# A change to a kernel

A Trainium2 kernel in raw Bass. Each change is traced through the code before it is run; then its result is given, and at the end why.

## The inputs

From the reference program:

~~~python
kernel_name = 'mk_adaln_d1_jaxref_r8_f7d8bc'
~~~

The reference program's inputs, by name, type and shape:

~~~text
L0_attn_x: float32 [16, 512, 128]
L0_attn_Win: float32 [128, 256]
L0_attn_bin_: float32 [256]
L0_attn_Bp: float32 [256, 16]
L0_attn_Cp: float32 [16, 256]
L0_attn_Dp: float32 [256]
L0_attn_Wout: float32 [256, 128]
L0_attn_bout: float32 [128]
L0_ffn_Wr: float32 [128, 8]
L0_ffn_br: float32 [8]
L0_ffn_W1: float32 [8, 128, 512]
L0_ffn_b1: float32 [8, 512]
L0_ffn_g1: float32 [8, 512]
L0_ffn_be1: float32 [8, 512]
L0_ffn_W2: float32 [8, 512, 128]
L0_ffn_b2: float32 [8, 128]
L0_ffn_g2: float32 [8, 128]
L0_ffn_be2: float32 [8, 128]
L0_c: float32 [16, 128]
L0_wmod: float32 [128, 768]
~~~

## The kernel

This version passes the check below. Parts that the changes do not touch are left out, as marked.

~~~python
from contextlib import ExitStack
import concourse.bass as bass
from concourse import mybir
def adaln_ssm_moe_kernel(nc, x_in, win_in, bin_in, bp_in, cp_in, dp_in, wout_in, bout_in, wr_in, br_in,
                         w1_in, b1_in, g1_in, be1_in, w2_in, b2_in, g2_in, be2_in, c_in, wmod_in, out):
    F32, F32R, BF16 = mybir.dt.float32, mybir.dt.float32r, mybir.dt.bfloat16
    I32, U32 = mybir.dt.int32, mybir.dt.uint32
    ALU = mybir.AluOpType
    ACT = mybir.ActivationFunctionType
    AX = mybir.AxisListType.X
    B, L, D = x_in.shape
    P = 128
    J = L // P
# ... lines 14 to 17 left out
    E, _, F = w1_in.shape
# ... lines 19 to 23 left out
    EXPERT_TILES = TOPK * NT + E - 1
    SPARE = E * REGION
    NSPARE = EXPERT_TILES - TOPK * NT
    TAGS = 2
    ROW = TAGS + D
    TOKEN, EXPERT, H = slice(0, 1), slice(1, 2), slice(TAGS, TAGS + D)
    LOGITS = slice(TAGS + D, TAGS + D + E)
    NOWHERE = 65536.0
    ROUND1_BATCHES = 4
    GROUP_ENDS = (ROUND1_BATCHES, 7, 10, 13, 14, 15, 16)
# ... lines 34 to 45 left out
    with ExitStack() as ctx:
# ... lines 47 to 50 left out
        bank = [ctx.enter_context(nc.psum_tensor(f"bank{n}", [P, 512], F32)) for n in range(8)]
# ... lines 52 to 96 left out
        WIDE = P + E
        ident_wr = sb("ident_wr", [P, WIDE])
        ident, wr = ident_wr[:, 0:P], ident_wr[:, P:WIDE]
        before = sb("before", [P, P], BF16)
        ones = sb("ones", [P, P], BF16)
# ... lines 102 to 130 left out
        h2T = [sb(f"h2T_{q}", [P, L]) for q in range(2)]
        RING = 6
        rows_ring = sb("rows_ring", [P, RING, J, TAGS + WIDE])
        rows = [rows_ring[:, k, :, :] for k in range(RING)]
        last_rows = rows_ring[:, RING - 1, :, :].rearrange("p j r -> p (j r)")
        cp = last_rows[0:NS, 0:DI]
        g1r, be1r = [last_rows[0:E * CF, DI + n * P:DI + (n + 1) * P] for n in range(2)]
        offs = rows_ring[:, RING - 2, 0, 0:P].bitcast(I32)
# ... lines 139 to 142 left out
        hots = [sb(f"hots_{q}", [P, J + 1, E], BF16) for q in range(2)]
        region = sb("region", [P, E], BF16)
        placed = [sb(f"placed_{q}", [P, J, TOPK, E]) for q in range(2)]
        slot = [sb(f"slot_{k}", [P, J, TOPK], I32) for k in range(RING)]
        GROUPS = len(GROUP_ENDS)
        EE = GROUPS * E
        cnt = sb("cnt", [P, EE])
        cnt_i = sb("cnt_i", [P, GROUPS, E], I32)
# ... lines 151 to 167 left out
        tile_e = sb("tile_e", [P, EXPERT_TILES])
        experts = sb("experts", [P, EXPERT_TILES], I32)
        tile_row = sb("tile_row", [P, EXPERT_TILES], I32)
        hrow = [sb(f"hrow_{n}", [P, ROW])[:] for n in range(SLOTS)]
        DEPTH = 3
        h3hi = [sb(f"h3hi_{q}", [P, P], F32R)[:] for q in range(DEPTH)]
        h3lo = [sb(f"h3lo_{q}", [P, P], F32R)[:] for q in range(DEPTH)]
        r = [t[:] for t in h1T] + [decay[:]]
        rT = [t[:] for t in h2T] + [third_rT[:].bitcast(F32)]
        stf = [sb(f"stf_{q}", [P, 6]) for q in range(2)]
        mve = [sb(f"mve_{q}", [P, 2, 2]) for q in range(2)]
        sde = [sb(f"sde_{q}", [P, 2]) for q in range(2)]
        rse = [sb(f"rse_{q}", [P, 2]) for q in range(2)]
        v0 = [wmod[:, n * D:(n + 1) * D] for n in range(2)]
        v = [sb(f"v_{q}", [P, D]) for q in range(2)]
        sty = [sb(f"sty_{q}", [P, 6]) for q in range(2)]
        vg = [sb(f"vg_{q}", [P, D]) for q in range(2)]
        VS = 8
        vs = [wmod[:, (2 + n) * D:(3 + n) * D] for n in range(4)] + [win[:, n * D:(n + 1) * D] for n in range(2)] + [sb(f"vs_{n}", [P, D])[:] for n in range(6, VS)]
        second_gains = [t[0:E, :] for t in vs[VS - 2:]]
        TARGETS = 32
        target = [sb(f"target_{n}", [P, 1], I32) for n in range(TARGETS)]
        gate = sb("gate", [P, TOPK, NT])
        ACC = slice(WIDE, WIDE + J * E)
        COUNTS = slice(WIDE + J * E, WIDE + J * E + E)
# ... lines 193 to 199 stand in the diff
        EARLY = EXPERT_TILES // 8 + 1 - EARLY_TURN
        FIRST_COMBINED, LAST_PIECE = 53, EXPERT_TILES + 1
        GB_PARTS = 4
# ... lines 203 to 209 stand in the diff
            return FIRST_COMBINED + (b * J + j) * (LAST_PIECE - FIRST_COMBINED) // (EARLY * J - 1)
        def pieces_at(i):
            return [(b, j) for b in range(EARLY) for j in range(J) if piece_tile(b, j) == i]
        assert all(tiles_for(b) + 14 <= piece_tile(b, 0) for b in range(EARLY))
        WIDE_UNTIL = 32
        xi_flat = [t[:].rearrange("p c l -> p (c l)") for t in xi]
        y += [xi_flat[0][:, n * D:(n + 1) * D] for n in range(RESULTS)]
        mix_flat = mixT_both[:].rearrange("p q l -> p (q l)")
        shift_rows = [shifts[:, n, :] for n in range(SLOTS)]
        shift_rows += [of[:, n * 3 * D:(n + 1) * 3 * D] for of in (xi_flat[1], mix_flat) for n in range(2)]
        shift_rows += [scan[0][:, 0:3 * D], scan[1][:, 0:3 * D], spare_gb[0][:, 0:3 * D], spare_gb[1][:, 0:3 * D].bitcast(F32)]
        def ring(i):
            return i % (2 * SLOTS) if i < WIDE_UNTIL else i % SLOTS
        def result_count(i):
            return 16 * (i // RESULTS + 1)
        def shift_lane(i):
            return ring(i) // 2 if i < WIDE_UNTIL else ring(i)
        def shift_uses(i):
            until = i // 2 * 2 + 2 if i < WIDE_UNTIL else i + 1
            return sum(shift_lane(m) == shift_lane(i) for m in range(until))
        def last_user(i):
            return max((m for m in range(i) if ring(m) == ring(i)), default=None)
        early01 = [t[:].rearrange("p c l -> p (c l)").rearrange("p (j k) -> p j k", j=J) for t in xi]
        early_gb = [t[:, :].rearrange("p (j d) -> p j d", j=J) for t in scan]
        idle_rows = rows_ring[:].rearrange("p k j r -> p (k j r)")
# ... lines 235 to 266 left out
        (x1_ready, n2_ready, t2_done, h2T_ready, back_done, rows_ready, logit_ready, best_ready,
         besti_ready, hot_ready, hots_ready, carry_ready, rank_done, placed_ready, slot_ready,
         ids_ready) = [sem(n) for n in (
             "x1_ready", "n2_ready", "t2_done", "h2T_ready", "back_done", "rows_ready", "logit_ready",
# ... lines 271 to 276 left out
        ROW_LANES = 6
        rows_stored = [sem(f"row_group_stored{m}") for m in range(ROW_LANES)]
        sums_done, sums_copied, sums_stored, sums_loaded, w2_ready = (
            sem("sums_done"), sem("sums_copied"), sem("sums_stored"), sem("sums_loaded"), sem("w2_ready"))
        count_done, counts_ready, table_step, spread_ready, spread_done, table_ready, padding_stored = (
            sem("count_done"), sem("counts_ready"), sem("table_step"), sem("spread_ready"), sem("spread_done"),
            sem("table_ready"), sem("padding_stored"))
        hrow_loaded = [sem(f"hrow_loaded{n}") for n in range(SLOTS)]
        (t3_done, h3hi_ready, h3lo_ready, h_done, r_ready, tr_done, rT_ready, y_done, stf_ready, v0_ready, v_ready, sty_ready,
         vg_ready, vs_ready, y_ready, target_ready) = [sem(n) for n in (
             "t3_done", "h3hi_ready", "h3lo_ready", "h_done", "r_ready", "tr_done", "rT_ready", "y_done", "stf_ready", "v0_ready",
# ... lines 288 to 301 left out
        def on(i, n):
            return not isinstance(i, int) or 0 <= i < n
# ... lines 304 to 314 left out
        def row_groups(batches, m):
            return 16 * len(range(m, batches * J * TOPK, ROW_LANES))
        def norms(s):
            return slice(0 if on(s - 3, EXPERT_TILES) else 1, 2 if on(s - 6, EXPERT_TILES) else 1)
        def run(step, first):
            for s in range(first, LAST1 + 1):
                step(s, s % 2, s // 2, s % RING)
# ... lines 322 to 329 left out
        def _(sp):
# ... lines 331 to 402 left out
            def rows_of_batches(count):
                for m in range(ROW_LANES):
                    sp.wait_ge(rows_stored[m], row_groups(count, m))
# ... lines 406 to 417 left out
            def load_next(i):
                if i % AT_ONCE == 0:
                    load_row_numbers(i)
                sp.wait_ge(t3_done, i + 1 - SLOTS)
# ... lines 422 to 429 left out
            def store_padding(e):
                if e == 0:
                    sp.wait_ge(counts_ready, 1)
                if e % AT_ONCE == 0:
                    _, values = nc.values_load_multi_w_load_instructions(
                        cnt_i[0:1, GROUPS - 1, e:e + AT_ONCE], engines=(mybir.EngineType.SP,), min_val=0, max_val=T)
# ... lines 436 to 513 left out
        def _(pool):
# ... lines 515 to 518 left out
            nc.gpsimd.memset(ones[:], 1.0).then_inc(pool_consts, 1)
            pool.wait_ge(dve_setup, SETUP_PADDING)
            nc.gpsimd.memset(b2_rows, 0.0).then_inc(b2_zeroed, 1)
            def rows_of(b):
                pool.wait_ge(rows_ready, b + 1)
# ... lines 524 to 526 left out
            def store_rows(q, n, g):
                if g >= ROW_LANES:
                    pool.wait_ge(rows_stored[g % ROW_LANES], 16 * (g // ROW_LANES))
                    pool.nop(nofuse=True)
                nc.gpsimd.indirect_dma_start(
                    out=rows_d, out_offset=bass.IndirectOffsetOnAxis(ap=slot[q][:, n // TOPK, n % TOPK:n % TOPK + 1], axis=0),
                    in_=rows[q][:, n // TOPK, 0:ROW], in_offset=None).then_inc(rows_stored[g % ROW_LANES], 16)
            sent = [0]
            def store_next(count):
                for n in range(sent[0], sent[0] + count):
                    store_rows(n // (J * TOPK) % RING, n % (J * TOPK), n)
# ... lines 538 to 614 left out
        @block.scalar
        def _(act):
            act.wait_ge(c_loaded, 16)
            nc.scalar.activation(c_act[:], c_sb[:], ACT.Silu).then_inc(act_setup, 1)
            act.wait_ge(dve_setup, SETUP_PADDING)
            for e in range(E):
                ins = nc.scalar.activation(b1_parts[:, e, :], padding[:, TAGS:TAGS + 1].broadcast_to([P, F]), ACT.Copy)
            ins.then_inc(act_setup, 1)
            def split_b1():
                act.wait_ge(gains_loaded, 80)
                act.wait_ge(dve_setup, SETUP_PADDING)
                nc.scalar.activation(b1hi, b1f[:], ACT.Copy).then_inc(act_setup, 1)
                nc.scalar.activation(onesr[:], onesf[:], ACT.Copy).then_inc(act_setup, 1)
            def normalise(b, dst, x_tiles, rs_, nm_, pieces):
                for j in pieces:
                    ins = nc.scalar.activation(dst[:, j:j + 1, :], X[:, bass.ds(b * J + j, 1), :], ACT.Identity,
                                               bias=nm_[:, x_tiles + j:x_tiles + j + 1],
                                               scale=rs_[:, x_tiles + j:x_tiles + j + 1])
                return ins
            def high_part(i, of):
                act.wait_ge(t3_done, i + 1)
                nc.scalar.activation(h3hi[i % DEPTH], of, ACT.Copy).then_inc(h3hi_ready, 1)
            def hidden(i):
                act.wait_ge(h_done, i + 1)
                nc.scalar.activation(r[i % DEPTH], bank[1 + i % 2][:], ACT.Relu).then_inc(r_ready, 1)
# ... lines 640 to 646 stand in the diff
                    act.wait_ge(xi1_done, s + 1)
                    nc.scalar.activation(xi[q][:, 1, :], bank[2][:], ACT.Silu, bias=bcol[:, 1:2]).then_inc(xi1_ready, 1)
                if on(s - 2, B):
# ... lines 650 to 660 stand in the diff
                        normalise(s + 1, n1[1 - q], 0, rs12[:, s, :], nm12[:, s, :], range(J)).then_inc(n1_ready, 1)
                    else:
                        normalise(s + 1, n1[1 - q], J, rs[1 - q], nm[1 - q], range(J)).then_inc(n1_ready, 1)
                if on(s - SPLIT_FROM, E):
                    if s == SPLIT_FROM:
                        act.wait_ge(w1_loaded, 16 * (E // W1E))
                    part = slice(s - SPLIT_FROM, s - SPLIT_FROM + 1)
                    nc.scalar.activation(W1hi[:, part, :], w1_raw[:, part, :], ACT.Copy).then_inc(w1hi_ready, 1)
                if isinstance(s, int) and s == -1:
                    act.wait_ge(dve_setup, SETUP_MOD)
                if on(s + 1, B):
                    act.wait_ge(t1_done, s + 2)
                    nc.scalar.activation(h1T[1 - q][:], bank[0][:], ACT.Identity, bias=mod[:, 0, bass.ds(s + 1, 1)],
                                         scale=mod[:, 1, bass.ds(s + 1, 1)]).then_inc(h1T_ready, 1)
# ... lines 675 to 688 stand in the diff
                                         scale=mod[:, 2, bass.ds(s, 1)]).then_inc(mix_ready, 1)
                if on(s - 1, B):
                    normalise(s - 1, n2[1 - q], 0, rs[q], nm[q], range(J // 2, J)).then_inc(n2_ready, 1)
# ... lines 692 to 699 stand in the diff
                nc.scalar.activation(root_of_eps[:], eps[:], ACT.Sqrt)
            def early_y0g(b, j):
                if b == 0 and j == 0:
                    act.wait_ge(gates_ready, 1)
                if j == 0:
                    act.wait_ge(early_loaded[b % 2], b // 2 * 16 + 16)
                    if b >= 2:
                        act.wait_ge(early_sum_ready, (b - 1) * J)
                nc.scalar.activation(y0g[b % 2][:, j, :], early01[b % 2][:, j, 0:D], ACT.Copy,
                                     scale=gate[:, 0, b * J + j:b * J + j + 1]).then_inc(early_y0g_ready, 1)
            def late_y0g(b, groups):
                if groups[0] == 0:
                    act.wait_ge(late_loaded[b], 16)
                for j in groups:
                    nc.scalar.activation(late01[b][:, j, 0:D], late01[b][:, j, 0:D], ACT.Copy,
                                         scale=gate[:, 0, b * J + j:b * J + j + 1]).then_inc(early_y0g_ready, 1)
# ... lines 716 to 722 stand in the diff
                    hidden(s - 1)
                if on(s - 3, EXPERT_TILES) and s >= EXPERT_TILES:
                    hidden_turned(s - 3)
                if on(s - 5, EXPERT_TILES):
                    act.wait_ge(v0_ready, s - 4)
# ... lines 728 to 734 stand in the diff
                    act.wait_ge(rse_ready, s - 4)
                    if on(s - 8 - VS, EXPERT_TILES):
                        act.wait_ge(y_ready, s - 7 - VS)
                    nc.scalar.activation(vs[(s - 8) % VS], vg[q][:], ACT.Copy, scale=rse[q][:, 1:2]).then_inc(vs_ready, 1)
                if on(s - 3, EXPERT_TILES) or on(s - 6, EXPERT_TILES):
                    both = norms(s)
                    act.wait_ge(mve_ready, s - 2)
                    nc.scalar.activation(sde[q][:, both], mve[q][:, both, 1], ACT.Sqrt, bias=eps[:]).then_inc(sde_ready, 1)
                for b, j in pieces_at(s):
                    early_y0g(b, j)
                if s == EXPERT_TILES + 3:
                    late_y0g(EARLY, range(HALF))
                if s == EXPERT_TILES + 4:
                    late_y0g(EARLY, range(HALF, J))
            run_tiles(expert_step)
            def write_late(b):
                act.wait_ge(late_total_done, b - TURNED + 1)
                nc.scalar.activation(X[:, tiles(b), :], late_total[b], ACT.Copy).then_inc(late_out_ready, 1)
            def late_y1g(b):
                for j in range(J):
                    ins = nc.scalar.activation(late01[b][:, j, D:2 * D], late01[b][:, j, D:2 * D], ACT.Copy,
                                               scale=gate[:, 1, b * J + j:b * J + j + 1])
                ins.then_inc(late_y1g_ready, 1)
            late_y0g(12, range(J))
            for b in sums_in_banks:
# ... lines 760 to 769 left out
        def _(dve):
# ... lines 771 to 783 left out
            vec.memset(hots[0][:, J, :], 0.0)
# ... lines 785 to 844 left out
            def round1_table(s, m):
# ... lines 846 to 849 left out
                    dve.wait_ge(placed_ready, ROUND1_BATCHES + 1)
                else:
                    after_table_steps()
                if n == 0:
                    table_step_done(vec.tensor_scalar(nt_i[:, 0:E], cnt_i[:, 0, :], P.bit_length() - 1, None, ALU.logical_shift_right))
                if n == 1:
                    table_step_done(vec.tensor_copy(nt_f[:, 0:E], nt_i[:, 0:E]))
                if n == 2:
                    vec.tensor_copy(full[:, E:2 * E], nt_f[:, 0:E])
                    table_step_done(vec.tensor_scalar(jump[:, 0:E], nt_f[:, 0:E], -float(P), float(REGION), ALU.mult, ALU.add))
                if n == 3:
                    ends_of(E)
                if n == 4:
                    passed(E)
                if n == 5:
                    own_sums(E)
                if n == 6:
                    own_first_row()
                if n == 7:
                    spread_out()
                if n == 8:
                    table_step_done(vec.scalar_tensor_tensor(hop[:, 0:E], full[:, E:2 * E], float(ROUND1), ends[:, 0:E], ALU.add, ALU.subtract))
                if n == 9:
                    table_step_done(vec.scalar_tensor_tensor(full[:, 0:E], hop[:, 0:E], 0.0, full[:, E:2 * E], ALU.max, ALU.min))
            def round2_table(n):
                if n == 0:
                    dve.wait_ge(count_done, 1)
                    vec.tensor_copy(cnt_i[:, GROUPS - 1, :], bank[5][:, 0:E]).then_inc(counts_ready, 1)
                if n == 1:
                    dve.wait_ge(counts_ready, 1)
                if n > 1:
                    after_table_steps()
                if n == 1:
                    table_step_done(vec.tensor_scalar(cnt[:], cnt_i[:].rearrange("p g e -> p (g e)"), float(P - 1), None, ALU.add))
                if n == 2:
                    table_step_done(vec.tensor_copy(nt_i[:], cnt[:]))
                if n == 3:
                    table_step_done(vec.tensor_scalar(nt_i[:], nt_i[:], P.bit_length() - 1, None, ALU.logical_shift_right))
                if n == 4:
                    table_step_done(vec.tensor_copy(full[:, E:E + EE], nt_i[:]))
                if n == 5:
                    vec.tensor_tensor(nt_f[:], full[:, E:E + EE], full[:, 0:EE], ALU.subtract)
                    table_step_done(vec.scalar_tensor_tensor(
                        begin_row[:, 0:EE].rearrange("p (g e) -> p g e", e=E), full[:, 0:EE].rearrange("p (g e) -> p g e", e=E), float(P),
                        base_e[:].rearrange("p (o e) -> p o e", o=1).broadcast_to([P, GROUPS, E]), ALU.mult, ALU.add))
                if n == 6:
                    table_step_done(vec.tensor_tensor(step_of[:], begin_row[:, 1:EE + 1], begin_row[:, 0:EE], ALU.subtract))
                if n == 7:
                    ends_of(EE)
                    table_step_done(vec.scalar_tensor_tensor(jump[:], nt_f[:], -float(P), step_of[:], ALU.mult, ALU.add))
                if n == 8:
                    passed(EE)
                if n == 9:
                    own_sums(EE)
                if n == 10:
# ... lines 905 to 944 left out
                table_link(vec.tensor_tensor(sq_, rs_, rs_, ALU.mult))
                table_link(vec.scalar_tensor_tensor(hv_, sq_, -0.5 * 0.375 ** 3, ve_, ALU.mult, ALU.mult))
                table_link(vec.scalar_tensor_tensor(rs_, hv_, 1.5 * 0.375, rs_, ALU.add, ALU.mult))
                vec.scalar_tensor_tensor(nm_, mv[b % 2][:, J:2 * J, 0], -1.0, rs_, ALU.mult, ALU.mult).then_inc(nm_ready, 1)
            def scale_w2(s, m):
                n = (s - W2_FROM) * W2_PIECES + m
                if 0 <= n < E * CF:
                    if n == 0:
                        dve.wait_ge(sums_loaded, 16)
                    ins = vec.scalar_tensor_tensor(W2[:, n:n + 1, :], W2[:, n:n + 1, :], g1T[:, n:n + 1],
                                                   means[:, n // CF:n // CF + 1, :], ALU.mult, ALU.subtract)
                    if m == W2_PIECES - 1 or n == E * CF - 1:
                        ins.then_inc(w2_ready, 1)
            def copy_sums(half):
                part = slice(half * E // 2, (half + 1) * E // 2)
                dve.wait_ge(sums_done, half + 1)
                dve.wait_ge(b2_loaded, 16)
                vec.tensor_tensor(w2_sums[:, part, :], bank[4][0:2, :].rearrange("k (e d) -> k e d", d=D),
                                  b2_rows[:, part, :], ALU.add).then_inc(sums_copied, 1)
            def low_part(i, of):
                dve.wait_ge(h3hi_ready, i + 1)
                vec.tensor_tensor(h3lo[i % DEPTH], of, h3hi[i % DEPTH], ALU.subtract).then_inc(h3lo_ready, 1)
            def hidden_stats(i):
                dve.wait_ge(r_ready, i + 1)
# ... lines 969 to 979 stand in the diff
                following = on(s + 3, B) and s >= 1
                root = s + 1 if s >= 1 else 1
                k3 = (k - 3) % RING
                any_norm = on(a, B) or on(b, B)
# ... lines 984 to 989 stand in the diff
                    first_norm(3)
                    gains_setup()
                if on(s - SPLIT_FROM - 1, E):
                    part = slice(s - SPLIT_FROM - 1, s - SPLIT_FROM)
                    dve.wait_ge(w1hi_ready, s - SPLIT_FROM)
                    vec.tensor_tensor(W1lo[:, part, :], w1_raw[:, part, :], W1hi[:, part, :], ALU.subtract).then_inc(w1lo_ready, 1)
                if s == SUMS_FROM + E // 2:
                    copy_sums(0)
                if s == SUMS_FROM + E:
                    copy_sums(1)
                if on(c, B):
                    dve.wait_ge(rows_ready, c + 1)
                    vec.tensor_tensor(logit[p][:], rows[k3][:, :, LOGITS],
                                      br[:].rearrange("p (o e) -> p o e", o=1).broadcast_to([P, J, E]),
                                      ALU.add).then_inc(logit_ready, 1)
                scale_w2(s, 0)
                round1_table(s, 0)
                if on(c, B):
                    dve.wait_ge(logit_ready, c + 1)
                    dve.nop(nofuse=True)
                    for j in range(J):
                        ins = vec.max(best[:, c * J + j, :], logit[p][:, j, :])
                    ins.then_inc(best_ready, 1)
                scale_w2(s, 1)
# ... lines 1014 to 1022 left out
                if on(c, B):
# ... lines 1024 to 1028 left out
                    vec.tensor_copy(rows[k3][:, :, 0], token[:, tiles(c)])
                    dve.wait_ge(hot_ready, c + 1)
                    vec.tensor_tensor(hots[p][:, 0:J, :], hot[p][:, :, 0, :], hot[p][:, :, 1, :], ALU.add).then_inc(hots_ready, 1)
                if on(a, B):
                    xa = X[:, tiles(a), :]
                    dve.wait_ge(mix_done, s)
                    vec.tensor_tensor(xa, xa, bank[5][:].rearrange("p (j d) -> p j d", j=J), ALU.add).then_inc(x1_ready, 1)
                if on(c, B):
                    vec.tensor_copy(rows[k3][:, :, 1], besti[p][:, :, 0]).then_inc(ids_ready, 1)
                if on(a, B):
                    dve.wait_ge(x1_ready, s)
# ... lines 1040 to 1097 left out
                if on(c, B):
                    dve.wait_ge(rank_done, c + 1)
                    if c in GROUP_ENDS[:-1]:
                        vec.tensor_copy(cnt_i[:, GROUP_ENDS.index(c), :], bank[7][:, COUNTS])
# ... lines 1102 to 1110 left out
                if on(c, B):
                    with nc.allow_low_precision(reason="a whole number up to 64"):
                        vec.tensor_reduce(hots[q][:, J, :], hots[p][:].rearrange("p j e -> p e j"), axis=AX,
# ... lines 1114 to 1128 left out
            mixer_step(FIRST1, 0, FIRST1 // 2, FIRST1 % RING)
# ... lines 1130 to 1199 left out
            def last_step(s, n):
                q, p = n % 2, 1 - n % 2
                if on(s - 5, EXPERT_TILES):
                    values(s, q, p)
                if on(s - 3, EXPERT_TILES):
                    hidden_norm(s, q, p)
                if on(s - 2, EXPERT_TILES):
                    hidden_stats(s - 2)
                if on(s - 6, EXPERT_TILES):
                    value_stats(s, q)
                    value_norm(s, q).then_inc(mve_ready, 1)
                reciprocals(s, p)
                scaled(s, p)
            def expert_step(s, n):
                if s >= EXPERT_TILES:
                    last_step(s, n)
                    return
                q, p = n % 2, 1 - n % 2
                if s == TABLE2_STEPS + 1:
                    dve.wait_ge(spread_done, 2)
                    dve.wait_ge(y_done, TABLE2_STEPS - 3)
                    write_table(bank[5], ROUND1, EXPERT_TILES)
                    dve.wait_ge(table_ready, 2)
                if on(s - 5, EXPERT_TILES):
                    values(s, q, p)
                if on(s - 4, EXPERT_TILES) or on(s - 7, EXPERT_TILES):
                    reciprocals(s, p)
# ... lines 1227 to 1238 stand in the diff
                if on(s - 3, EXPERT_TILES) or on(s - 6, EXPERT_TILES):
                    ins.then_inc(mve_ready, 1)
                if on(s, TABLE2_STEPS):
                    round2_table(s)
                if on(s, EXPERT_TILES):
                    target_of(s, n % SLOTS)
                for b, j in pieces_at(s - 1):
                    early_sum(b, j)
                if isinstance(s, int) and s == 4:
                    all_gates()
            def all_gates():
                dve.wait_ge(half_gate_ready, 1)
                vec.tensor_scalar(gate[:, 1, :], gate[:, 0, :], -0.5, 0.5, ALU.mult, ALU.add)
                vec.tensor_scalar(gate[:, 0, :], gate[:, 0, :], 0.5, 0.5, ALU.mult, ALU.add).then_inc(gates_ready, 1)
            def early_sum(b, j):
                dve.wait_ge(early_y0g_ready, b * J + j + 1)
                if b >= 2 and j == 0:
                    dve.wait_ge(early_gb_ready, (b - 1) * J)
                ins = vec.scalar_tensor_tensor(ysum[b % 2][:, j, :], early01[b % 2][:, j, D:2 * D],
                                               gate[:, 1, b * J + j:b * J + j + 1], y0g[b % 2][:, j, :], ALU.mult, ALU.add)
                ins.then_inc(early_sum_ready, 1)
            def late_sum(b, groups):
                for j in groups:
                    dve.wait_ge(early_y0g_ready, b * J + j + 1)
                    ins = vec.scalar_tensor_tensor(late_sums[b][:, j, :], late01[b][:, j, D:2 * D],
# ... lines 1264 to 1294 left out
        def _(pe):
            mm, tr = nc.tensor.matmul, nc.tensor.transpose
# ... lines 1297 to 1299 left out
            def keep_busy(times, to=6):
                for _ in range(times):
                    mm(bank[to][:, 0:P], ident[:], ident[:], start=True, stop=True)
# ... lines 1303 to 1305 left out
            for n in range(5):
                mm(bank[4][:, n * B:(n + 1) * B], wmod[:, n * D:(n + 1) * D], cT[:], start=True, stop=True)
            mm(bank[4][0:B, D:2 * D], cT[:], wmod[:, 5 * D:6 * D], start=True, stop=True).then_inc(pe_setup, 1)
# ... lines 1309 to 1317 left out
            def sums_of(e):
# ... lines 1319 to 1323 left out
                for ch in range(CF):
                    ins = mm(bank[4][0:2, e * D % 512:e * D % 512 + D], be1_g1m[:, e * CF + ch, :],
# ... lines 1326 to 1333 left out
            def load_expert(i):
                _, values = nc.values_load_multi_w_load_instructions(
                    experts[0:1, i:i + 1], engines=(mybir.EngineType.PE,), min_val=0, max_val=E - 1,
                    skip_runtime_bounds_check_because="a count of experts, cut off at E - 1")
                expert_of[i] = values[0]
            def turn_rows(i, to):
                row_slot = i % SLOTS
                pe.wait_ge(hrow_loaded[row_slot], (i + SLOTS - row_slot) * (16 // SLOTS))
                tr(to, hrow[row_slot][:, H], ident[:]).then_inc(t3_done, 1)
            def hidden(i):
                e, q = expert_of[i], i % 2
                h = bank[1 + q][:].rearrange("p (o f) -> p o f", o=1)
                pe.wait_ge(h3lo_ready, i + 1)
                if i >= 2:
                    pe.wait_ge(r_ready, i - 1)
                mm(h, onesr[:], b1_parts[:, bass.ds(e, 1), :], start=True, stop=False)
                mm(h, h3hi[i % DEPTH], W1hi[:, bass.ds(e, 1), :], start=False, stop=False)
                mm(h, h3hi[i % DEPTH], W1lo[:, bass.ds(e, 1), :], start=False, stop=False)
                mm(h, h3lo[i % DEPTH], W1hi[:, bass.ds(e, 1), :], start=False, stop=True).then_inc(h_done, 1)
            def turn_hidden(i):
                pe.wait_ge(r_ready, i + 1)
                for ch in range(CF):
                    ins = tr(bank[3 * (1 - i % 2)][:, ch * P:(ch + 1) * P], r[i % DEPTH][:, ch * P:(ch + 1) * P], ident[:])
                ins.then_inc(tr_done, 1)
            def mixer_step(s, q, e, k):
                p = 1 - q
                if s == B:
                    pe.wait_ge(w1lo_ready, E)
# ... lines 1362 to 1367 stand in the diff
                    mm(bank[2][:], win[:, P:2 * P], h1T[q][:], start=True, stop=True).then_inc(xi1_done, 1)
                if on(s - 1, B):
                    pe.wait_ge(mix_ready, s)
                    transpose_batch(5, lambda j: mixT[p][:, j * P:(j + 1) * P]).then_inc(mix_done, 1)
                if on(s - 2, B):
                    pe.wait_ge(n2_ready, s - 1)
                    if on(s - 3, B):
                        pe.wait_ge(rows_ready, s - 2)
                    transpose_batch(6, lambda j: n2[q][:, j, :]).then_inc(t2_done, 1)
                if on(s - 3, B):
                    acc = bank[7][:, ACC].rearrange("p (j e) -> p j e", j=J)
                    pe.wait_ge(hots_ready, s - 2)
                    if isinstance(s, int) and s - 3 in GROUP_ENDS[:-1]:
                        pe.wait_ge(carry_ready, s - 3)
                        mm(bank[7][:, COUNTS], ones[:], hots[p][:, J, :], start=True, stop=True)
                    if isinstance(s, int) and s - 3 == TABLE1_WRITTEN:
                        pe.wait_ge(spread_ready, 1)
                        mm(bank[7][:, TABLE:TABLE + 2 * P], onesf[:], spread[:].rearrange("p t i -> p (t i)"), start=True, stop=True).then_inc(spread_done, 1)
                    mm(acc, before[:], hots[p][:, 0:J, :], start=True, stop=False)
                    mm(acc, ones[:], region[:].rearrange("p (o e) -> p o e", o=1).broadcast_to([P, J, E]), start=False, stop=False)
                    for j in range(J - 1):
                        mm(acc[:, j + 1:J, :], ones[:], hots[p][:, j:j + 1, :].broadcast_to([P, J - 1 - j, E]),
                           start=False, stop=False)
                    if on(s - 4, B):
# ... lines 1392 to 1400 stand in the diff
                    pe.wait_ge(xi0_ready, s + 1)
                    mm(bank[3][:], wz[:, 0, :], xi[q][:, 0, :], start=True, stop=False)
                    pe.wait_ge(xi1_ready, s + 1)
                    mm(bank[3][:], wz[:, 1, :], xi[q][:, 1, :], start=False, stop=False)
                    mm(bank[3][:, 1:L], wv[:, 0, :], xi[q][:, 0, 0:L - 1], start=False, stop=False)
                    mm(bank[3][:, 1:L], wv[:, 1, :], xi[q][:, 1, 0:L - 1], start=False, stop=True).then_inc(z_done, 1)
                if on(s + 1, B):
                    pe.wait_ge(n1_ready, s + 2)
# ... lines 1409 to 1425 stand in the diff
                    gains()
                if on(s - SUMS_FROM, E):
                    sums_of(s - SUMS_FROM)
            run(mixer_step, FIRST1)
            pe.wait_ge(carry_ready, B)
            pe.wait_ge(x1_ready, B)
            mm(bank[5][:, 0:E], ones[:], hots[B % 2][:, J, :], start=True, stop=True).then_inc(count_done, 1)
            pe.wait_ge(placed_ready, B)
            pe.wait_ge(rows_ready, B)
            pe.wait_ge(w2_ready, W2_STEPS)
            def expert_step(s, n):
# ... lines 1437 to 1444 stand in the diff
                    e4 = expert_of[s - 4]
                    acc = bank[4 + q][:, 0:D].rearrange("p (o d) -> p o d", o=1)
                    pe.wait_ge(rT_ready, s - 3)
                    if on(s - 6, EXPERT_TILES):
                        pe.wait_ge(v0_ready, s - 5)
                    if s == TABLE2_STEPS:
                        pe.wait_ge(spread_ready, 2)
                        mm(bank[5][:, TABLE:TABLE + 2 * P], onesf[:], spread[:].rearrange("p t i -> p (t i)"), start=True, stop=True).then_inc(spread_done, 1)
                    for ch in range(CF):
# ... lines 1454 to 1460 stand in the diff
            run_tiles(expert_step)
            pe.wait_ge(r_ready, EXPERT_TILES)
            pe.wait_ge(rT_ready, EXPERT_TILES)
            for b in range(TURNED, LAST):
                mm(late_total[b], ident[:], X[:, tiles(b), :], start=True, stop=False)
            pe.wait_ge(v0_ready, EXPERT_TILES)
            keep_busy(24, to=5)
            def sum_of_halves(b, half):
                if half == 0:
                    pe.wait_ge(early_y0g_ready, (b + 1) * J)
                else:
                    pe.wait_ge(late_y1g_ready, b - min(sums_in_banks) + 1)
                ins = mm(sums_in_banks[b], ident[:], late01[b][:, :, half * D:(half + 1) * D], start=(half == 0), stop=(half == 1))
                if half == 1:
                    ins.then_inc(late_sum_done, 1)
            def total_of(b):
                pe.wait_ge(late_gb_ready, b - TURNED + 1)
                mm(late_total[b], ident[:], late_products[b], start=False, stop=True).then_inc(late_total_done, 1)
            sum_of_halves(13, 0)
            total_of(10)
            sum_of_halves(13, 1)
            total_of(11)
            sum_of_halves(14, 0)
            sum_of_halves(14, 1)
# ... lines 1485 to 1505 left out
~~~

## The check

Each version is built for the chip and then run in the instruction-level simulator with its race detector on. The run must end, and the outputs must be finite and agree with the reference within bounds. A version can fail by a data race, a semaphore race, a deadlock, NaN or inf, wrong values, a read of memory that it has not written, or a refusal by the build. The simulator fills memory that was never written with NaN and refuses most reads of bytes that still belong to an earlier tile.

## Change 1, to the kernel above

~~~diff
--- before.py
+++ after.py
@@ -193,7 +193,10 @@
         TABLE = WIDE + J * E + E
         back = bank[6][:, 0:(J - 1) * WIDE].rearrange("p (j c) -> p j c", c=WIDE)
         back_last = bank[7][:, 0:WIDE].rearrange("p (j c) -> p j c", c=WIDE)
-        first_rows = [bank[4][:, 0:P], bank[0][:, 0:P]]
+        first_rows = [bank[4][:, 0:P], bank[0][:, 0:P], bank[5][:, P:2 * P], bank[5][:, 2 * P:3 * P]]
+        last_back = bank[4][:, 0:WIDE].rearrange("p (j c) -> p j c", c=WIDE)
+        def turned_rows(i):
+            return first_rows[i] if i < len(first_rows) else bank[6 + i % 2][:, 0:P]
         y0g = n1
         ysum = n2
         EARLY_TURN = 6
@@ -203,7 +206,7 @@
         LAST = B - 1
         HALF = J // 2
         LAST_SHIFTED = EXPERT_TILES - 5
-        EARLY_H = 2
+        EARLY_H = 3
         def tiles_for(b):
             return GROUP_ENDS[[b < end for end in GROUP_ENDS].index(True)] * J * TOPK + E - 1
         def piece_tile(b, j):
@@ -640,7 +643,17 @@
             def hidden_turned(i):
                 act.wait_ge(tr_done, i + 1)
                 nc.scalar.activation(rT[i % DEPTH], bank[3 * (1 - i % 2)][:], ACT.Copy).then_inc(rT_ready, 1)
+            def copy_back(s, k):
+                act.wait_ge(back_done, s - 1)
+                k2 = (k - 2) % RING
+                if on(s - 2 - RING, B):
+                    for m in range(ROW_LANES):
+                        act.wait_ge(rows_stored[m], row_groups(s - 1 - RING, m))
+                nc.scalar.activation(rows[k2][:, 0:J - 1, TAGS:], back, ACT.Copy)
+                nc.scalar.activation(rows[k2][:, J - 1:J, TAGS:], last_back if s >= B else back_last, ACT.Copy).then_inc(rows_ready, 1)
             def mixer_step(s, q, e, k):
+                if s == B:
+                    hidden(0)
                 if on(s, B):
                     act.wait_ge(xi0_done, s + 1)
                     nc.scalar.activation(xi[q][:, 0, :], bank[1][:], ACT.Silu, bias=bcol[:, 0:1]).then_inc(xi0_ready, 1)
@@ -650,11 +663,14 @@
                     act.wait_ge(t2_done, s - 1)
                     nc.scalar.activation(h2T[q][:], bank[6][:], ACT.Identity, bias=mod[:, 3, bass.ds(s - 2, 1)],
                                          scale=mod[:, 4, bass.ds(s - 2, 1)]).then_inc(h2T_ready, 1)
+                if s == B - 1:
+                    high_part(0, turned_rows(0))
+                    high_part(1, turned_rows(1))
                 if s == B:
-                    for i in range(EARLY_H):
-                        high_part(i, first_rows[i])
-                if s == B + 1:
-                    hidden(0)
+                    hidden(1)
+                    copy_back(s, k)
+                    high_part(2, turned_rows(2))
+                    hidden_turned(0)
                 if on(s + 1, B):
                     act.wait_ge(nm_ready, s + 2)
                     if s in (0, 1):
@@ -675,14 +691,8 @@
                 if on(s - 1, B):
                     act.wait_ge(nm_ready, s + 3)
                     normalise(s - 1, n2[1 - q], 0, rs[q], nm[q], range(J // 2))
-                if on(s - 2, B):
-                    act.wait_ge(back_done, s - 1)
-                    k2 = (k - 2) % RING
-                    if on(s - 2 - RING, B):
-                        for m in range(ROW_LANES):
-                            act.wait_ge(rows_stored[m], row_groups(s - 1 - RING, m))
-                    nc.scalar.activation(rows[k2][:, 0:J - 1, TAGS:], back, ACT.Copy)
-                    nc.scalar.activation(rows[k2][:, J - 1:J, TAGS:], back_last, ACT.Copy).then_inc(rows_ready, 1)
+                if on(s - 2, B) and s != B:
+                    copy_back(s, k)
                 if on(s, B):
                     act.wait_ge(scan_ready, s + 1)
                     nc.scalar.activation(mixT[q][:], scan[q][:], ACT.Identity, bias=ga_bout[:, bass.ds(s, 1)],
@@ -692,8 +702,8 @@
                 if isinstance(s, int) and s == 0:
                     split_b1()
             run(mixer_step, FIRST1)
-            hidden(1)
-            hidden_turned(0)
+            hidden(2)
+            hidden_turned(1)
             def half_gates():
                 act.wait_ge(lead_ready, 1)
                 nc.scalar.activation(gate[:, 0, :], lead[:], ACT.Tanh, scale=0.5).then_inc(half_gate_ready, 1)
@@ -716,7 +726,7 @@
             def expert_step(s, n):
                 q = n % 2
                 if on(s + 1, EXPERT_TILES) and s + 1 >= EARLY_H:
-                    high_part(s + 1, bank[7 - q][:, 0:P])
+                    high_part(s + 1, turned_rows(s + 1))
                 if s == 1:
                     half_gates()
                 if on(s - 1, EXPERT_TILES) and s - 1 >= EARLY_H:
@@ -728,7 +738,7 @@
                     if on(s - 7, EXPERT_TILES):
                         act.wait_ge(vg_ready, s - 6)
                     nc.scalar.activation(v[1 - q][:], v0[1 - q], ACT.Relu).then_inc(v_ready, 1)
-                if on(s - 3, EXPERT_TILES) and 3 < s < EXPERT_TILES:
+                if on(s - 3, EXPERT_TILES) and 4 < s < EXPERT_TILES:
                     hidden_turned(s - 3)
                 if on(s - 8, LAST_SHIFTED):
                     act.wait_ge(vg_ready, s - 7)
@@ -969,11 +979,13 @@
                 dve.nop(nofuse=True)
                 vec.bn_stats(stf[i % 2][:], r[i % DEPTH]).then_inc(stf_ready, 1)
             def mixer_step(s, q, e, k):
+                if s == B:
+                    low_part(0, turned_rows(0))
                 if s == B + 1:
-                    for i in range(EARLY_H):
-                        low_part(i, first_rows[i])
+                    low_part(2, turned_rows(2))
+                    hidden_stats(0)
                 if s == B + 2:
-                    hidden_stats(0)
+                    hidden_stats(1)
                 p = 1 - q
                 both = slice(0 if on(s - 1, B) else J, 2 * J if on(s + 2, B) else J)
                 a, b, c = s - 1, s + 2, s - 3
@@ -984,6 +996,8 @@
                 if on(a, B):
                     dve.wait_ge(z_done, s)
                     vec.tensor_tensor_scan(scan[p][:], decay[:], bank[3][:], 0.0, ALU.mult, ALU.add).then_inc(scan_ready, 1)
+                if s == B:
+                    low_part(1, turned_rows(1))
                 if s == 1:
                     dve.wait_ge(first_mv_ready, 3)
                     root_of(2)
@@ -1227,12 +1241,12 @@
                 if on(s - 7, EXPERT_TILES):
                     scaled(s, p)
                 if on(s + 1, EXPERT_TILES) and s + 1 >= EARLY_H:
-                    low_part(s + 1, bank[6 + p][:, 0:P])
+                    low_part(s + 1, turned_rows(s + 1))
                 if on(s - 6, EXPERT_TILES):
                     value_stats(s, q)
                 if on(s - 3, EXPERT_TILES):
                     ins = hidden_norm(s, q, p)
-                if on(s - 2, EXPERT_TILES) and s > 2:
+                if on(s - 2, EXPERT_TILES) and s > 3:
                     hidden_stats(s - 2)
                 if on(s - 6, EXPERT_TILES):
                     ins = value_norm(s, q)
@@ -1362,6 +1376,8 @@
                     pe.wait_ge(b1_stored, 32)
                     pe.wait_ge(table_ready, 1)
                     load_expert(0)
+                    hidden(0)
+                    load_expert(1)
                 if on(s, B):
                     pe.wait_ge(h1T_ready, s + 1)
                     mm(bank[1][:], win[:, 0:P], h1T[q][:], start=True, stop=True).then_inc(xi0_done, 1)
@@ -1392,9 +1408,12 @@
                         pe.wait_ge(carry_ready, s - 3)
                     mm(acc, ones[:], hots[p][:, J:J + 1, :].broadcast_to([P, J, E]),
                        start=False, stop=True).then_inc(rank_done, 1)
+                if s == B - 1:
+                    turn_rows(0, turned_rows(0))
+                    turn_rows(1, turned_rows(1))
                 if s == B:
-                    for i in range(EARLY_H):
-                        turn_rows(i, first_rows[i])
+                    hidden(1)
+                    load_expert(2)
                 if isinstance(s, int) and s == 0:
                     pe.wait_ge(dve_setup, SETUP_MIX)
                 if on(s, B):
@@ -1409,17 +1428,21 @@
                     transpose_batch(0, lambda j: n1[p][:, j, :]).then_inc(t1_done, 1)
                 if on(s - 2, B):
                     pe.wait_ge(h2T_ready, s - 1)
-                    if on(s - 3, B):
+                    if on(s - 3, B) and s < B:
                         pe.wait_ge(placed_ready, s - 2)
+                    after = last_back if s >= B else back_last
                     for j in range(J):
-                        ins = mm(back[:, j, :] if j < J - 1 else back_last[:, 0, :], h2T[q][:, j * P:(j + 1) * P], ident_wr[:],
+                        ins = mm(back[:, j, :] if j < J - 1 else after[:, 0, :], h2T[q][:, j * P:(j + 1) * P], ident_wr[:],
                                  start=True, stop=True)
                     ins.then_inc(back_done, 1)
-                if s in (B, B + 1):
-                    hidden(s - B)
-                    load_expert(s - B + 1)
-                if s == B + 1:
+                if s == B:
                     turn_hidden(0)
+                    pe.wait_ge(x1_ready, B)
+                    turn_rows(2, turned_rows(2))
+                    turn_rows(3, turned_rows(3))
+                    turn_hidden(1)
+                    hidden(2)
+                    load_expert(3)
                 if isinstance(s, int) and s == -1:
                     keep_busy(3)
                 if isinstance(s, int) and s == 0:
@@ -1437,8 +1460,8 @@
                 q = n % 2
                 if on(s, EXPERT_TILES) and s >= EARLY_H:
                     hidden(s)
-                if on(s + 2, EXPERT_TILES):
-                    turn_rows(s + 2, bank[6 + q][:, 0:P])
+                if on(s + 2, EXPERT_TILES) and s + 2 >= len(first_rows):
+                    turn_rows(s + 2, turned_rows(s + 2))
                 if on(s + 1, EXPERT_TILES) and s + 1 > EARLY_H:
                     load_expert(s + 1)
                 if on(s - 4, EXPERT_TILES):
@@ -1454,7 +1477,7 @@
                         ins = mm(acc, rT[(s - 4) % DEPTH][:, ch * P:(ch + 1) * P], W2[:, bass.ds(e4 * CF + ch, 1), :],
                                  start=(ch == 0), stop=(ch == CF - 1))
                     ins.then_inc(y_done, 1)
-                if on(s - 2, EXPERT_TILES) and s > 2:
+                if on(s - 2, EXPERT_TILES) and s > 3:
                     turn_hidden(s - 2)
                 if s == TABLE2_STEPS + 2:
                     pe.wait_ge(table_ready, 2)
~~~

### Trace

1. The diff, in order:
- `first_rows` grows to four: bank4[0:P], bank0[0:P], bank5[P:2P], bank5[2P:3P]. `last_back` is bank4[0:WIDE]. `turned_rows(i)` uses bank 6+i%2 from i=4.
- `EARLY_H` goes from 2 to 3.
- ACT: `copy_back` is factored out. `hidden(0)`, `hidden(1)`, `high_part(0..2)` and `hidden_turned(0)` move into mixer steps 15 and 16, with `hidden(2)` and `hidden_turned(1)` after the run. The expert guard becomes `4 < s`.
- DVE: `low_part(0)` and `(1)` move to step 16, `low_part(2)` and `hidden_stats(0)` to step 17, `hidden_stats(1)` to step 18. The guard becomes `s > 3`.
- PE: `turn_rows(0)` and `(1)` go to step 15. Hiddens 0, 1, 2, `turn_hidden` 0 and 1, and `turn_rows` 2 and 3 go to step 16. The back matmul uses bank4 from s=16 and drops its `placed_ready` wait there. Expert guards shift.

2. Bank0, tile 1 (B=16, J=4). PE step 15 begins with `pe.wait_ge(h1T_ready, s + 1)`, which is 16, so ACT has read the last t1 transpose out of bank0. The next bank0 write is `turn_hidden(1)`. It waits for r_ready 2, which needs h_done 2, h3lo_ready 2 and therefore both reads of tile 1. Bank0 is ordered.

3. Bank4, tile 0. The earlier user is `sums_of`, read by `copy_sums(1)` at SUMS_FROM+E; SUMS_FROM is not printed, so that margin cannot be computed. Tile 0 is then read by `high_part(0)` in ACT step 15 and `low_part(0)` at the head of DVE step 16. The overlapping `last_back` write in PE step 16 follows `hidden(0)`, whose `pe.wait_ge(h3lo_ready, i + 1)` covers both readers. At s=17 the bank is rewritten. `pe.wait_ge(rows_ready, s - 2)` there is 15, exactly what ACT's step 16 `copy_back` posts. Before the y matmuls PE waits for rows_ready 16. The dropped `placed_ready` wait protected bank7, which is no longer written there.

4. Is there a cycle over steps 15 to 17? PE 15 turns tiles 0 and 1 after the rank matmuls. It needs `hrow_loaded`; SP's first loads and the table-1 write are in omitted lines. ACT 15 does `high_part(0)` and `(1)`, later waiting for scan_ready 16. DVE 16 does `low_part(0)`, then waits for z_done 16, posted by PE 15 with no need of step 16. PE 16 `hidden(0)` needs h3lo_ready 1, and `hidden(1)` needs h3lo_ready 2, right after the scan. `turn_hidden(0)` needs r_ready 1 from the head of ACT 16. x1_ready 16 comes from DVE 16 after mix_done 16, already posted earlier in PE 16. `hidden(2)` needs DVE 17's `low_part(2)`, which needs ACT 16's `high_part(2)` and t3_done 3, both preceding. No cycle among the printed waits.

5. Reused operands. r[0]=h1T[0] was last a matmul operand at s=14. r[1]=h1T[1] was read at s=15, and h_done 2 is later. r[2]=decay is overwritten by `hidden(2)` after h_done 3, which depends on DVE step 17, past the last scan. rT[0]=h2T[0]: `hidden_turned(0)` waits for tr_done 1, and `turn_hidden(0)` stands behind batch 14's back matmuls on PE, which the Trainium skill's TensorE page says complete in program order. For rT[1]=h2T[1], tr_done 2 comes before batch 15's back matmuls. However, `hidden_turned(1)` is after the run, and ACT step 17's `copy_back` waited for back_done 16. That closes it.

6. Bank3 for `turn_hidden(0)`: the last z is read by the scan, giving scan_ready 16 and then mix_ready 16, which PE waits for in step 16. Hidden banks 1 and 2 were released by xi0_ready 16 and xi1_ready 16; the second bank1 use waits for r_ready 1.

7. Coverage of indices. `hidden`: 0, 1, 2 early, then s>=3. `turn_hidden`: 0, 1, then i=2 at s=4. `hidden_turned`: 0, 1, then i=2 at s=5. Stats: 0, 1, then 2 at s=4, after `hidden_norm` freed stf[0] at s=3. `turn_rows`: 0 to 3, then 4 at s=2. `load_expert`: 0 to 3, then 4 at s=3. Each occurs once and in order. The parity of banks 6 and 7 agrees with the old expressions.

8. Bank5, the new place. Is the mixer's data out? `pe.wait_ge(x1_ready, B)` stands before `turn_rows(2, turned_rows(2))`, so DVE's last bank5 read is finished. Tile bytes 128:256 and 256:384 do not overlap each other, nor counts 0:8.

9. Does one bank holding two tiles stay free of simultaneous access? PE issues:
`turn_rows(2, turned_rows(2))`
`turn_rows(3, turned_rows(3))`
The first posts t3_done 3. ACT's `high_part(2, ...)` waits `act.wait_ge(t3_done, i + 1)`, which is 3, and then reads bank5[:, 128:256]. Meanwhile the second transpose writes bank5[:, 256:384] on the same 128 partitions. It waits only for `hrow_loaded`; ACT waits for nothing of t3_done 4. So the TensorE write and the ScalarE read in bank5 are unordered. The Trainium skill's PSUM page says such a pair on one bank and quadrant raises PSUM_COLLISION even at disjoint columns, and asks for guarding by bank. DVE's `low_part(2)` has h3hi_ready 3 as its wait, again not t3_done 4.

10. Does another wait close it? Between t3_done 3 and the ACT read there is only ACT's own queue: hidden(1), then `copy_back` with back_done 15. None depends on tile 3's transpose. The printed code elsewhere respects banks: DVE waits `y_done, TABLE2_STEPS - 3` besides `spread_done` before reading the table columns, and the old pair of first tiles stood in different banks.

11. Further bank5 traffic: tile 3 remains there until ACT's `high_part(3)` in expert step 2. The count matmul into bank5[:, 0:E] waits for carry_ready 16 and x1_ready 16, and DVE's counts copy for count_done. ACT step 2 waits for t3_done 4, long satisfied, and after `half_gates` for lead_ready, whose producer is omitted. No printed line orders that ACT read against the count write or DVE's read. The data of tile 3 itself survives, since start=True clears bits only.

12. Weighing: indices, values and waits otherwise trace clean, and byte ranges are ordered. The fault met first is in PE step 16: tile 3's transpose into bank5 against ACT's read of tile 2 in the same bank. It is unordered on every schedule, though caught only if the detector works by bank. The forecast is a race by PSUM bank conflict; the remaining doubt is the granularity of the detector.

Verdict before the run: it fails with a data race (chance of passing: 32 in 100).

### Result

The version failed with a data race.

~~~text
PsumBankConflict: PSUM bank conflict (core 0): Activation READ(bank5) and the earlier PE WRITE(bank5) both use PSUM bank 5, partitions 0-31, and nothing orders them: the earlier instruction is PE instruction #507 and engine Activation is only synchronized with PE instructions through #506.
Prior Instruction I-13359 :  PE Matmult wait:S[hrow_loaded3]>=16 out=[dt.float32@bank5_set+256:[[512, 128], [1, 128]]] in=[dt.float32@ident_wr_set:[[136, 128], [1, 128]], dt.float32@hrow_3_set+2:[[130, 128], [1, 128]]] start_tensor_calc=True stop_tensor_calc=True is_transpose=True tile_size=(128, 128) tile_position=(0, 0)  update:S[t3_done]++1
Current Instruction I-5564 : ACT Activation wait:S[t3_done]>=3 out=[dt.float32r@h3hi_2_set:[[128, 128], [1, 128]]] in=[dt.float32@bank5_set+128:[[512, 128], [1, 128]], 0, 1, 0] func=ActivationFunctionType.Copy  update:S[h3hi_ready]++1
~~~

## Trying a fix

Step 9 found this. PE instruction #507, which waits for hrow_loaded3 and writes bank5+256, is `turn_rows(3, turned_rows(3))`; the Activation read of bank5+128 after t3_done>=3 is `high_part(2, turned_rows(2))`, ordered only through #506. Tile 3 needs another bank; bank 7 from expert step 1 also cures step 11.

~~~diff
--- before.py
+++ after.py
@@ -194,5 +194,5 @@
         back = bank[6][:, 0:(J - 1) * WIDE].rearrange("p (j c) -> p j c", c=WIDE)
         back_last = bank[7][:, 0:WIDE].rearrange("p (j c) -> p j c", c=WIDE)
-        first_rows = [bank[4][:, 0:P], bank[0][:, 0:P], bank[5][:, P:2 * P], bank[5][:, 2 * P:3 * P]]
+        first_rows = [bank[4][:, 0:P], bank[0][:, 0:P], bank[5][:, P:2 * P]]
         last_back = bank[4][:, 0:WIDE].rearrange("p (j c) -> p j c", c=WIDE)
         def turned_rows(i):
@@ -1440,5 +1440,4 @@
                     pe.wait_ge(x1_ready, B)
                     turn_rows(2, turned_rows(2))
-                    turn_rows(3, turned_rows(3))
                     turn_hidden(1)
                     hidden(2)
~~~

Tile 3 now goes to bank 7 in PE expert step 1, after `placed_ready` 16, as before the change. Bank 5 holds only tile 2, and `hidden(2)` waits for both its readers before the count matmul. The lists still cover every tile once, and `t3_done` keeps its order. Bank 4 against `copy_sums(1)` and the early row loads rest on omitted lines; a second fault there remains possible, but a pass is likelier. Chance of passing: 77 in 100.

The patched version passed the check.

The pass confirms that the bank 5 conflict is gone and that bank 7 is free for tile 3 in expert step 1; the patched version was not run on a chip. The patch cures the fault and gives up the early turn of tile 3, one part of the change. The alternative of moving `turn_rows(3, turned_rows(3))` behind `hidden(2)` would order this pair, but leave step 11's open. `copy_sums(1)` and the row loads rested on left-out lines.

## Why change 1 failed

The rule goes by bank and quadrant, not by bytes: it comes from the message and from the PSUM page of the Trainium skill. Before the change the first two tiles stood in banks 4 and 0 and later ones alternated between banks 6 and 7. A bank's next tile was turned only after `hidden` had waited for `h3lo_ready`, which covers both readers of the tile before it.

A chip would be harmed wherever the two accesses overlap in time: error 1004 and mostly wrong data in the read.

The trace in hindsight. Step 9 decided it; step 10 shut off the other orderings. Both hold.

Step 11 named a second conflict, the count matmul and its copy in bank 5 against ACT's read of tile 3. The patched version does not have it, because tile 3 is turned into bank 7. Whether the pair would have been reported depends on the producer of `lead_ready`, which is left out, and it was not run. Step 12's doubt about the detector's granularity is settled: it works by bank. The ranges that step 8 calls bytes are fp32 columns; its finding that they do not overlap holds.

Step 3 (`SUMS_FROM`), step 4 (SP's loads) and step 11 (`lead_ready`) rested on left-out lines, and said so.

To carry over. When a change puts two transposed tiles into one PSUM bank, check that each reader of the first is ordered after the write of the second, or that the second write is ordered after the first tile's readers, and that later accesses to the same bank and quadrant by another engine are ordered against both tiles' writes and reads; disjoint columns order nothing.
